# A change to a kernel

A Trainium2 kernel in Tile for eight cores. Each change is traced through the code before it is run; then its result is given, and at the end why.

## The inputs

From the reference program:

~~~python
kernel_name = 'mk_perceiver_d1_seqx_r4_888383'
~~~

The reference program's inputs, by name, type and shape, before any split over the cores:

~~~text
x: bfloat16 [8, 64, 512]
ctx_1024: bfloat16 [8, 1601, 256]
L0_xattn_Wq: bfloat16 [512, 2048]
L0_xattn_Wk: bfloat16 [256, 2048]
L0_xattn_Wv: bfloat16 [256, 2048]
L0_xattn_Wo: bfloat16 [2048, 512]
L0_xattn_gq: bfloat16 [128]
L0_xattn_gk: bfloat16 [128]
L0_attn_w_attn: bfloat16 [512, 1536]
L0_attn_b_attn: bfloat16 [1536]
L0_attn_w_proj: bfloat16 [512, 512]
L0_attn_b_proj: bfloat16 [512]
L0_ffn_w_gate_up: bfloat16 [4096, 512]
L0_ffn_w_proj: bfloat16 [512, 2048]
~~~

## The kernel

This version passes the check below.

~~~python
import concourse.bass as bass
import concourse.tile as tile
from concourse import mybir
from concourse.masks import make_identity
F32 = mybir.dt.float32
BF = mybir.dt.bfloat16
AF = mybir.ActivationFunctionType
ALU = mybir.AluOpType
AX = mybir.AxisListType
ALL = ("core_a", "core_b", "hbm")
NT = 13
SAFE = 40.0
MAN = {mybir.EngineType.PE, mybir.EngineType.Activation, mybir.EngineType.DVE, mybir.EngineType.Pool}
NTOK = 1601
NG = 4
RLAST = NTOK - 12 * 128
def input_shard_spec():
    return {
        "x": (ALL, None, None),
        "ctx_1024": (ALL, None, None),
        "L0_ffn_w_gate_up": (ALL, None),
        "L0_ffn_w_proj": (None, ALL),
    }
def rows(t):
    return 128 if t < NT - 1 else RLAST
def kernel(tc, ins, outs):
    nc = tc.nc
    V, S, P, T, SY = nc.vector, nc.scalar, nc.gpsimd, nc.tensor, nc.sync
    out = outs[0]
    x, ctx = ins["x"], ins["ctx_1024"]
    S.preload_act_table_set("natural_log_exp_and_others")
    with tc.sbuf_pool(name="w", bufs=1) as w, tc.sbuf_pool(name="rot", bufs=2) as rot:
        early_cm = tc.sbuf_pool(name="early", bufs=1)
        early = early_cm.__enter__()
        ct = w.tile([128, NT, 256], BF, name="ct")
        wk = w.tile([128, 2, 2048], BF, name="wk")
        wq = early.tile([128, 4, 2048], BF, name="wq")
        wv = w.tile([128, 2, 2048], BF, name="wv")
        wo = w.tile([128, 16, 512], BF, name="wo")
        wa = w.tile([128, 4, 1536], BF, name="wa")
        wpa = w.tile([128, 4, 512], BF, name="wpa")
        wraw = early.tile([128, 3072], BF, name="wraw")
        xin = w.tile([128, 256], BF, name="xin")
        prow = w.tile([10, 128], BF, name="prow")
        bvB = w.tile([128, 256], BF, name="bvB")
        bpB = w.tile([128, 256], BF, name="bpB")
        wk_src = ins["L0_xattn_Wk"][:, :].rearrange("(k p) n -> p k n", p=128)
        wq_src = ins["L0_xattn_Wq"][:, :].rearrange("(k p) n -> p k n", p=128)
        def ld_wk(g):
            SY.dma_start(out=wk[:, :, g * 512:g * 512 + 512], in_=wk_src[:, :, g * 512:g * 512 + 512])
        def ld_wq(g):
            SY.dma_start(out=wq[:, :, g * 512:g * 512 + 512], in_=wq_src[:, :, g * 512:g * 512 + 512])
        def ld_ct(a, b):
            SY.dma_start(out=ct[:, a:b, :], in_=ctx[0, a * 128:b * 128, :].rearrange("(t p) c -> p t c", p=128))
        S.dma_start(out=wk[:, :, 0:512], in_=wk_src[:, :, 0:512])
        ld_ct(0, 4)
        for hf, eng in enumerate((SY, S)):
            eng.dma_start(out=xin[hf * 64:hf * 64 + 64, :], in_=x[0, :, hf * 256:hf * 256 + 256])
        ld_ct(4, 8)
        ld_wq(0)
        SY.dma_start(out=prow[0:8, :], in_=ins["L0_attn_b_attn"][0:1024].rearrange("(r f) -> r f", f=128))
        SY.dma_start(out=prow[8:9, :], in_=ins["L0_xattn_gq"][:].unsqueeze(0))
        SY.dma_start(out=prow[9:10, :], in_=ins["L0_xattn_gk"][:].unsqueeze(0))
        gqk = w.tile([128, 2, 128], BF, name="gqk")
        for i, nm in enumerate(("L0_xattn_gq", "L0_xattn_gk")):
            SY.dma_start(out=gqk[:, i, :], in_=ins[nm][:].unsqueeze(0).broadcast_to([128, 128]))
        ld_ct(8, 12)
        SY.dma_start(out=ct[0:RLAST, 12, :], in_=ctx[0, 1536:1601, :])
        ld_wk(1)
        ld_wq(1)
        SY.dma_start(out=wraw[:, 0:2048].rearrange("p (r n) -> p r n", r=4), in_=ins["L0_ffn_w_gate_up"][:, :].rearrange("(r p) n -> p r n", p=128))
        SY.dma_start(out=wraw[:, 2048:3072].rearrange("p (r n) -> p r n", r=4), in_=ins["L0_ffn_w_proj"][:, :].rearrange("(r p) n -> p r n", p=128))
        ld_wk(2)
        ld_wq(2)
        ld_wk(3)
        ld_wq(3)
        SY.dma_start(out=wv[:], in_=ins["L0_xattn_Wv"][:, :].rearrange("(k p) n -> p k n", p=128))
        SY.dma_start(out=wo[:], in_=ins["L0_xattn_Wo"][:, :].rearrange("(k p) n -> p k n", p=128))
        SY.dma_start(out=wa[:], in_=ins["L0_attn_w_attn"][:, :].rearrange("(k p) n -> p k n", p=128))
        SY.dma_start(out=wpa[:], in_=ins["L0_attn_w_proj"][:, :].rearrange("(k p) n -> p k n", p=128))
        for hf in range(2):
            SY.dma_start(out=bvB[hf * 64:hf * 64 + 64, :], in_=ins["L0_attn_b_attn"][1024 + hf * 256:1280 + hf * 256].unsqueeze(0).broadcast_to([64, 256]))
            SY.dma_start(out=bpB[hf * 64:hf * 64 + 64, :], in_=ins["L0_attn_b_proj"][hf * 256:hf * 256 + 256].unsqueeze(0).broadcast_to([64, 256]))
        ident = w.tile([128, 128], BF, name="ident")
        identf = w.tile([128, 128], F32, name="identf")
        ones = w.tile([128, 128], BF, name="ones")
        pair = w.tile([128, 128], F32, name="pair")
        eps5 = w.tile([128, 1], F32, name="eps5")
        V.memset(ones[:], 1.0)
        cinv = w.tile([128, 2], BF, name="cinv")
        V.memset(cinv[:, 0:1], 1.0 / 128)
        V.memset(cinv[:, 1:2], 1.0 / 2048)
        c512 = w.tile([128, 128], BF, name="c512")
        V.memset(c512[:], 1.0 / 512)
        V.memset(eps5[:], 1e-5)
        make_identity(nc, identf[:])
        P.tensor_copy(ident[:], identf[:])
        ctT = w.tile([128, 2, NT * 128], BF, name="ctT")
        pcol = w.tile([128, 10], F32, name="pcol")
        gvec = w.tile([128, 1], F32, name="gvec")
        X = xin
        rkA = w.tile([128, NT, 16], F32, name="rkA")
        nC = w.tile([128, 1], F32, name="nC")
        flag = w.tile([128, 1], mybir.dt.int32, name="flag")
        qT = w.tile([128, 16, 64], BF, name="qT")
        OT = w.tile([128, 16, 64], BF, name="OT")
        SH = w.tile([128, 3072], BF, name="SH")
        def ln_sq(src, mv, tag):
            junk = w.tile([128, 256], BF, name="junk" + tag)
            S.activation(junk[:], src, AF.Square, accum_out=mv[:, 1:2])
        def ln_stats(pool, src, mv, tag):
            rs = w.tile([128, 2], F32, name="rs" + tag)
            ps = pool.tile([128, 2], F32, name="lnps" + tag)
            T.matmul(ps[:], pair[:], mv[:], start=True, stop=True)
            V.scalar_tensor_tensor(rs[:, 0:1], ps[:, 0:1], ps[:, 0:1], eps5[:], ALU.mult, ALU.subtract, reverse1=True)
            S.activation(rs[:, 1:2], ps[:, 1:2], AF.Ln, bias=rs[:, 0:1])
            S.activation(rs[:, 1:2], rs[:, 1:2], AF.Exp, scale=-0.5)
            return ps[:, 0:1], rs[:, 1:2]
        def ln_apply(pool, src, mean, rstd, tag):
            xn = w.tile([128, 256], BF, name="xn" + tag)
            xT = w.tile([128, 2, 128], BF, name="xT" + tag)
            V.tensor_scalar(xn[:], src, mean, rstd, ALU.subtract, ALU.mult)
            yield
            pt = pool.tile([128, 2, 128], BF, name="lnpt" + tag)
            for j in range(2):
                T.transpose(pt[:, j, :], xn[:, j * 128:j * 128 + 128], ident[:])
            V.tensor_copy(xT[:], pt[:])
            yield xT
        def ln_center(pool, src, mv, tag, fill, n):
            xn = w.tile([128, 256], BF, name="xn" + tag)
            xT = w.tile([128, 2, 128], BF, name="xT" + tag)
            ps = pool.tile([128, 1], F32, name="lnps" + tag)
            T.matmul(ps[:], pair[:], mv[:], start=True, stop=True)
            V.tensor_scalar(xn[:], src, ps[:], None, ALU.subtract)
            fill(n[0])
            pt = pool.tile([128, 2, 128], BF, name="lnpt" + tag)
            for j in range(2):
                T.transpose(pt[:, j, :], xn[:, j * 128:j * 128 + 128], ident[:])
            V.tensor_copy(xT[:], pt[:])
            fill(n[1])
            xq = w.tile([128, 2, 128], BF, name="xq" + tag)
            S.activation(xq[:], xT[:], AF.Square)
            return xT, xq
        def ln_var(pool, xq, tag):
            pv = pool.tile([128, 65], F32, name="lnv" + tag)
            for kt in range(4):
                T.matmul(pv[:, 0:64], c512[:], xq[:, kt % 2, (kt // 2) * 64:(kt // 2) * 64 + 64], start=kt == 0, stop=kt == 3)
            for hf in range(2):
                for kt in range(4):
                    T.matmul(pv[hf * 64:hf * 64 + 64, 64:65], xq[:, kt % 2, (kt // 2) * 64:(kt // 2) * 64 + 64], c512[:, 0:1], start=kt == 0, stop=kt == 3)
            r = w.tile([128, 65], F32, name="rstd" + tag)
            S.activation(r[:], pv[:], AF.Ln, bias=eps5[:])
            S.activation(r[:], r[:], AF.Exp, scale=-0.5)
            return pv, r
        with tc.psum_pool(name="pA", bufs=1) as pA, tc.manual_schedule(engines=MAN):
            class KP:
                @staticmethod
                def tile(shape, dt, name, tag="K"):
                    return pA.tile(shape, dt, name=name, tag=tag, bufs=3)
            sst = pA.tile([128, NG * NT * 6], F32, name="ss")
            ss = sst[:, 0:NG * NT * 4].rearrange("p (g t h) -> p g t h", g=NG, t=NT)
            dn = sst[:, NG * NT * 4:NG * NT * 6].rearrange("p (g z t) -> p g z t", g=NG, z=2)
            V.memset(sst[:], 1.0)
            V.tensor_scalar(pair[:, 0:64], identf[:, 0:64], 1.0 / 512, None, ALU.mult)
            V.scalar_tensor_tensor(pair[:, 0:64], identf[:, 64:128], 1.0 / 512, pair[:, 0:64], ALU.mult, ALU.add)
            V.tensor_copy(pair[:, 64:128], pair[:, 0:64])
            class SP:
                @staticmethod
                def tile(shape, dt, name):
                    return pA.tile(shape, dt, name=name, tag="sc", bufs=2)
            class MP:
                @staticmethod
                def tile(shape, dt, name, tag="M"):
                    return pA.tile(shape, dt, name=name, tag="M", bufs=1)
            wup = KP.tile([128, 128], F32, name="wup")
            for _ in range(52):
                T.matmul(wup[:, 0:64], ones[:], ones[:, 0:64], start=True, stop=True)
            def ctx_T(b):
                n = 4 if b < 3 else 1
                if b == 0:
                    for hb2 in range(2):
                        pt = KP.tile([128, 2, 256], BF, name="ctp")
                        for t in range(2):
                            for c in range(2):
                                T.transpose(pt[:, c, t * 128:t * 128 + 128], ct[:, hb2 * 2 + t, c * 128:c * 128 + 128], ident[:])
                        V.tensor_copy(ctT[:, :, hb2 * 256:hb2 * 256 + 256], pt[:])
                    return
                pt = SP.tile([128, 2, 512], BF, name="ctp")
                for t in range(n):
                    tt = b * 4 + t
                    for c in range(2):
                        T.transpose(pt[:, c, t * 128:t * 128 + rows(tt)], ct[0:rows(tt), tt, c * 128:c * 128 + 128], ident[0:rows(tt), 0:rows(tt)])
                ncol = 512 if b < 3 else RLAST
                V.tensor_copy(ctT[:, :, b * 512:b * 512 + ncol], pt[:, :, 0:ncol])
            NS = NG * 3
            kTs, kSs, kTt, kSt, prs = {}, {}, {}, {}, {}
            Ut = {}
            def gc(s):
                return s // 3, s % 3
            def k_unit(s, hh, mid=None):
                g, c = gc(s)
                h = g * 4 + hh
                if hh == 0:
                    kTs[s] = rot.tile([128, 4, 512], BF, name="kT", bufs=3)
                    kSs[s] = rot.tile([128, 4, 512], BF, name="kS", bufs=3)
                ps = KP.tile([128, 512], F32, name="kps")
                for a, b in ((0, 256), (256, 512)) if s + hh == 0 else ((0, 512),):
                    for kt in range(2):
                        T.matmul(ps[:, a:b], wk[:, kt, h * 128:h * 128 + 128], ctT[:, kt, c * 512 + a:c * 512 + b], start=kt == 0, stop=kt == 1)
                r = mid and mid()
                (S.copy if hh in (0, 3) else V.tensor_copy)(kTs[s][:, hh, :], ps[:])
                if hh % 2 == 0:
                    P.tensor_tensor(kSs[s][:, hh, :], kTs[s][:, hh, :], kTs[s][:, hh, :], ALU.mult)
                else:
                    S.activation(kSs[s][:, hh, :], kTs[s][:, hh, :], AF.Square)
                return r
            def k_tail(g):
                kTt[g] = rot.tile([128, 4, RLAST], BF, name="kTt", bufs=2)
                kSt[g] = rot.tile([128, 4, RLAST], BF, name="kSt", bufs=2)
                ps = KP.tile([128, 4, RLAST], F32, name="kps4")
                for hh in range(4):
                    h = g * 4 + hh
                    for kt in range(2):
                        T.matmul(ps[:, hh, :], wk[:, kt, h * 128:h * 128 + 128], ctT[:, kt, 1536:NTOK], start=kt == 0, stop=kt == 1)
                V.tensor_copy(kTt[g][:], ps[:])
                P.tensor_tensor(kSt[g][:], kTt[g][:], kTt[g][:], ALU.mult)
            def tiles(s):
                g, c = gc(s)
                return list(range(c * 4, c * 4 + (5 if c == 2 else 4)))
            def kslice(main, tail, s, t, hh):
                g, c = gc(s)
                if t == 12:
                    return tail[g][:, hh, :]
                return main[s][:, hh, (t % 4) * 128:(t % 4) * 128 + 128]
            def sumsq(s):
                g, c = gc(s)
                for t in tiles(s):
                    for hh in range(4):
                        T.matmul(ss[0:rows(t), g, t, hh:hh + 1], kslice(kSs, kSt, s, t, hh), cinv[:, 0:1], start=True, stop=True)
            def rk(s):
                g, c = gc(s)
                n = len(tiles(s))
                r = rkA[:, c * 4:c * 4 + n, g * 4:g * 4 + 4]
                S.activation(r, ss[:, g, c * 4:c * 4 + n], AF.Ln, bias=eps5[:])
                S.activation(r, r, AF.Exp, scale=-0.5)
            sps = {}
            def score(s, j):
                g, c = gc(s)
                ts = [12] if j == 2 else [c * 4 + j * 2, c * 4 + j * 2 + 1]
                n, r = len(ts), rows(ts[0])
                if j == 0:
                    prs[s] = rot.tile([128, 5, 256], BF, name="pr", bufs=5)
                sc = pA.tile([128, 2, 4, 64], F32, name="sc", tag="sc", bufs=2)
                for u, t in enumerate(ts):
                    for hh in range(4):
                        T.matmul(sc[0:r, u, hh, :], kslice(kTs, kTt, s, t, hh), qT[:, g * 4 + hh, :], start=True, stop=True)
                sp = rot.tile([128, 2, 4, 64], F32, name="sp", bufs=3)
                V.tensor_tensor(sp[0:r, 0:n], sc[0:r, 0:n],
                                rkA[0:r, ts[0]:ts[0] + n, g * 4:g * 4 + 4].unsqueeze(3).broadcast_to([r, n, 4, 64]), ALU.mult)
                sps[s, j] = (sp, n, r)
            def expo(s, j):
                sp, n, r = sps[s, j]
                S.activation(prs[s][0:r, j * 2:j * 2 + n, :], sp[0:r, 0:n].rearrange("p u h q -> p u (h q)"), AF.Exp, bias=nC[0:r])
            def umm(s, j0, j1):
                g, c = gc(s)
                if c == 0 and j0 == 0:
                    Ut[g] = pA.tile([128, 2, 256], F32, name="U", tag="U", bufs=1)
                for j in range(j0, min(j1, len(tiles(s)))):
                    t = tiles(s)[j]
                    r = rows(t)
                    for c2 in range(2):
                        T.matmul(Ut[g][:, c2, :], ct[0:r, t, c2 * 128:c2 * 128 + 128], prs[s][0:r, j, :], start=t == 0 and c2 == 0, stop=t == NT - 1, skip_group_check=True)
            Usd, abd = {}, {}
            def dens(s):
                g, c = gc(s)
                for j, t in enumerate(tiles(s)):
                    for z in range(2):
                        T.matmul(dn[:, g, z, t:t + 1], prs[s][0:rows(t), j, z * 128:z * 128 + 128], ones[0:rows(t), 0:1], start=True, stop=True)
            def fin_u(g):
                Us = Usd[g] = rot.tile([128, 2, 256], BF, name="Us")
                V.tensor_copy(Us[:], Ut[g][:])
            def fin_den(g):
                rd = rot.tile([128, 2], F32, name="rd")
                dg = rot.tile([128, 2, 128], BF, name="dg")
                V.tensor_reduce(rd[:], dn[:, g], AX.X, ALU.add)
                V.reciprocal(rd[:], rd[:])
                P.tensor_tensor(dg[:], identf[:].unsqueeze(1).broadcast_to([128, 2, 128]), rd[:].unsqueeze(2).broadcast_to([128, 2, 128]), ALU.mult)
                abd[g] = dg
            rbd = {}
            def fin_rb(g, pool=MP):
                rb = pool.tile([128, 4, 64], F32, name="rb")
                T.matmul(rb[:].rearrange("p h q -> p (h q)"), ones[:], abd[g][:].rearrange("p z m -> p (z m)"), start=True, stop=True)
                rbd[g] = rot.tile([128, 4, 64], F32, name="rbs")
                S.copy(rbd[g][:], rb[:])
            def fin_o(g, n=1):
                po = MP.tile([128, 4, 64], F32, name="po")
                for hh in range(4):
                    h = g * 4 + hh
                    for c in range(2):
                        T.matmul(po[:, hh, :], wv[:, c, h * 128:h * 128 + 128], Usd[g][:, c, hh * 64:hh * 64 + 64], start=c == 0, stop=c == 1)
                for i in range(n):
                    hs = slice(i * 4 // n, (i + 1) * 4 // n)
                    V.tensor_tensor(OT[:, g * 4 + hs.start:g * 4 + hs.stop, :], po[:, hs], rbd[g][:, hs], ALU.mult)
            rb3 = []
            def den3(s, j0, j1):
                g, c = gc(s)
                for j in range(j0, min(j1, len(tiles(s)))):
                    t = tiles(s)[j]
                    T.matmul(rb3[0][:], ones[0:rows(t), :], prs[s][0:rows(t), j, :], start=t == 0, stop=t == NT - 1)
            def fin_rb3():
                rbd[NG - 1] = rot.tile([128, 4, 64], F32, name="rbs")
                r = rbd[NG - 1][:].rearrange("p h q -> p (h q)")
                S.activation(r, rb3[0][:], AF.Ln)
                S.activation(r, r, AF.Exp, scale=-1.0)
            def fin_x(g):
                for hh in range(4):
                    h = g * 4 + hh
                    for hf in range(2):
                        T.matmul(px[hf * 64:hf * 64 + 64, :], OT[:, h, :], wo[:, h, hf * 256:hf * 256 + 256], start=h == 0, stop=h == 15)
            qd = {}
            def q_a(g):
                pq = MP.tile([128, 256], F32, name="pq")
                for hh in range(4):
                    h = g * 4 + hh
                    for kt in range(4):
                        T.matmul(pq[:, hh * 64:hh * 64 + 64], wq[:, kt, h * 128:h * 128 + 128], xT1[:, kt % 2, (kt // 2) * 64:(kt // 2) * 64 + 64], start=kt == 0, stop=kt == 3)
                qs = rot.tile([128, 256], BF, name="qs")
                qr = rot.tile([128, 256], F32, name="qr")
                if g:
                    S.activation(qs[:], pq[:], AF.Square)
                V.tensor_scalar(qr[:], pq[:], gvec[:], None, ALU.mult)
                if not g:
                    S.activation(qs[:], pq[:], AF.Square)
                qd[g] = (qs, qr)
            def q_b(g):
                qs, qr = qd[g]
                p2 = MP.tile([128, 256], F32, name="p2")
                T.matmul(p2[:], ones[:], qs[:], start=True, stop=True)
                lq = rot.tile([128, 256], F32, name="lq")
                S.activation(lq[:], p2[:], AF.Ln, bias=eps5[:], scale=1.0 / 128)
                S.activation(lq[:], lq[:], AF.Exp, scale=-0.5)
                qd[g] = (qr, lq)
            def q_c(g):
                qr, lq = qd[g]
                V.tensor_tensor(qT[:, g * 4:g * 4 + 4, :].rearrange("p h q -> p (h q)"), qr[:], lq[:], ALU.mult)
            wr3 = wraw[:].rearrange("p (g e) -> p g e", e=64)
            sm = w.tile([128, 48], F32, name="sm")
            scb = w.tile([128, 48], BF, name="scb")
            rsc = w.tile([128, 48], F32, name="rsc")
            tq = early.tile([128, 3072], BF, name="tq")
            t2q = early.tile([128, 3072], BF, name="t2q")
            ptq = early.tile([128, 3072], BF, name="ptq")
            tq3 = tq[:].rearrange("p (g e) -> p g e", e=64)
            NQ, QG = 8, 6
            def q_scale(i):
                gs = slice(i * QG, i * QG + QG)
                V.tensor_reduce(sm[:, gs], wr3[:, gs, :], AX.X, ALU.add, apply_absolute_value=True)
            def q_div(i):
                gs = slice(i * QG, i * QG + QG)
                V.tensor_scalar(scb[:, gs], sm[:, gs], 1.0 / 64, 1e-8, ALU.mult, ALU.max)
                V.reciprocal(rsc[:, gs], scb[:, gs])
                P.tensor_tensor(tq3[:, gs, :], wr3[:, gs, :], rsc[:, gs].unsqueeze(2).broadcast_to([128, QG, 64]), ALU.mult)
            def q_cmp(i):
                cs = slice(i * QG * 64, (i + 1) * QG * 64)
                V.tensor_scalar(t2q[:, cs], tq[:, cs], -0.5, -1.0, ALU.is_lt, ALU.mult)
                V.tensor_scalar(ptq[:, cs], tq[:, cs], 0.5, None, ALU.is_gt)
            def q_mul(i):
                gs = slice(i * QG, i * QG + QG)
                cs = slice(i * QG * 64, (i + 1) * QG * 64)
                V.tensor_tensor(tq[:, cs], ptq[:, cs], t2q[:, cs], ALU.add)
                P.tensor_tensor(tq3[:, gs, :], tq3[:, gs, :], scb[:, gs].unsqueeze(2).broadcast_to([128, QG, 64]), ALU.mult)
            qwork = [(f, k - lag) for k in range(NQ + 3) for lag, f in enumerate((q_scale, q_div, q_cmp, q_mul)) if 0 <= k - lag < NQ]
            def q_piece():
                if qwork:
                    f, i = qwork.pop(0)
                    f(i)
            def quant_T(b):
                pt = MP.tile([128, 8, 128], BF, name="wtp")
                for i in range(8):
                    if b < 2:
                        kt, rt = b * 2 + i // 4, i % 4
                        src = tq[:, rt * 512 + kt * 128:rt * 512 + kt * 128 + 128]
                    else:
                        ht, dt = i // 4, i % 4
                        src = tq[:, 2048 + dt * 256 + ht * 128:2048 + dt * 256 + ht * 128 + 128]
                    T.transpose(pt[:, i, :], src, ident[:])
                V.tensor_copy(SH[:, b * 1024:b * 1024 + 1024], pt[:].rearrange("p i q -> p (i q)"))
            mv1 = w.tile([128, 2], F32, name="mv1")
            ctx_T(0)
            ln_sq(X[:], mv1, "1")
            for _ in range(8):
                T.matmul(wup[:, 0:64], ones[:], ones[:, 0:64], start=True, stop=True)
            V.tensor_reduce(mv1[:, 0:1], X[:], AX.X, ALU.add)
            maskf = w.tile([64, 128], F32, name="maskf")
            maskb = w.tile([64, 128], BF, name="maskb")
            P.memset(maskf[:], 0.0)
            for r in range(2):
                P.affine_select(out=maskf[:, r * 64:r * 64 + 64], in_=maskf[:, r * 64:r * 64 + 64], compare_op=ALU.is_ge, fill=-1e30, base=0, pattern=[[-1, 64]], channel_multiplier=1)
            P.tensor_copy(maskb[:], maskf[:])
            px = None
            for s in range(NS):
                g, c = gc(s)
                nq = (0, 0, 0, 0) if not 3 <= s <= 9 else (0, 1, 0, 1) if c == 2 else (1, 2, 1, 2)
                k_unit(s, 0)
                if s == 0:
                    mean1, rstd1 = ln_stats(MP, X[:], mv1, "1")
                if s >= 2:
                    score(s - 2, 0)
                for _ in range(nq[0]):
                    q_piece()
                k_unit(s, 1)
                if s == 0:
                    ln1 = ln_apply(SP, X[:], mean1, rstd1, "1")
                    next(ln1)
                    ctx_T(1)
                if s == 1:
                    q_b(0)
                    gg = early.tile([128, 128], F32, name="gg")
                    V.tensor_tensor(gg[:], gqk[:, 0, :], gqk[:, 1, :], ALU.mult)
                if c == 1 and g:
                    q_c(g)
                if s >= 4:
                    dens(s - 4)
                if s >= 1:
                    sumsq(s - 1)
                    rk(s - 1)
                if s >= 3:
                    umm(s - 3, 0, 2)
                for _ in range(nq[1]):
                    q_piece()
                if s == 10:
                    quant_T(0)
                r = k_unit(s, 2, (lambda: next(ln1)) if s == 0 else None)
                if s == 0:
                    xT1 = r
                    pp = pA.tile([128, 10], BF, name="pp", tag="U", bufs=1)
                    T.transpose(pp[:], prow[:], ident[0:10, 0:10])
                    V.tensor_copy(pcol[:], pp[:])
                    V.scalar_tensor_tensor(gvec[:], pcol[:, 8:9], 128.0 ** -0.5, pcol[:, 9:10], ALU.mult, ALU.mult)
                if s == 1:
                    q_c(0)
                    V.tensor_reduce(nC[:], gg[:], AX.X, ALU.max, apply_absolute_value=True)
                if c == 0 and s:
                    q_b(g)
                if s in (7, 11):
                    fin_rb((s - 7) // 4)
                if s >= 2:
                    score(s - 2, 1)
                    expo(s - 2, 0)
                if s >= 3:
                    umm(s - 3, 2, 5)
                for _ in range(nq[2]):
                    q_piece()
                if s == 10:
                    quant_T(1)
                if s == 1:
                    ctx_T(2)
                if c == 2:
                    k_tail(g)
                k_unit(s, 3)
                if s >= 2:
                    expo(s - 2, 1)
                    if (s - 2) % 3 == 2:
                        score(s - 2, 2)
                        expo(s - 2, 2)
                if s == 1:
                    ctx_T(3)
                if s == 0:
                    q_a(0)
                if c == 1 and g + 1 < NG:
                    q_a(g + 1)
                if s >= 3 and (s - 3) % 3 == 2:
                    fin_u((s - 3) // 3)
                if s >= 4 and (s - 4) % 3 == 2:
                    fin_den((s - 4) // 3)
                for _ in range(nq[3]):
                    q_piece()
                if s == 10:
                    quant_T(2)
                if s in (8, 11):
                    fin_o(s // 3 - 2)
                if s == 1:
                    V.tensor_scalar(nC[:], nC[:], -(128.0 ** 0.5), None, ALU.mult)
                if s == 2:
                    V.tensor_scalar(flag[:], nC[:], -SAFE, None, ALU.is_lt)
                if s == 3:
                    unsafe = nc.values_load(flag[0:1, 0:1], min_val=0, max_val=1)
                if s == 10:
                    early_cm.__exit__(None, None, None)
                    late_cm = tc.sbuf_pool(name="late", bufs=1, reuse_waits="tile")
                    late = late_cm.__enter__()
                    G = late.tile([128, 8, 3072], BF, name="G")
                    M = late.tile([128, 8, 256], BF, name="M")
                    gcm = tc.collective(replica_groups=[list(range(8))], shared_outs=[G[:]], sems=1)
                    gcc = gcm.__enter__()
                    gcc.remote_dma_broadcast_einops(G[:], SH[:], remote_sem=gcc.sems[0], repeat="R p f -> S p R f")
            L = NS - 1
            px = KP.tile([128, 256], F32, name="px")
            rb3.append(KP.tile([128, 256], F32, name="rb3"))
            score(L - 1, 0)
            dens(L - 3)
            sumsq(L)
            rk(L)
            score(L - 1, 1)
            expo(L - 1, 0)
            umm(L - 2, 0, 2)
            score(L, 0)
            expo(L - 1, 1)
            umm(L - 2, 2, 5)
            den3(L - 2, 0, 4)
            score(L, 1)
            expo(L, 0)
            umm(L - 1, 0, 2)
            score(L, 2)
            expo(L, 1)
            expo(L, 2)
            fin_den(NG - 2)
            den3(L - 1, 0, 2)
            umm(L - 1, 2, 5)
            den3(L - 1, 2, 4)
            umm(L, 0, 2)
            den3(L, 0, 2)
            fin_x(0)
            umm(L, 2, 5)
            den3(L, 2, 5)
            fin_rb(NG - 2, KP)
            fin_rb3()
            fin_u(NG - 1)
            fin_o(NG - 2)
            fin_x(1)
            fin_o(NG - 1, 2)
            fin_x(2)
            fin_x(NG - 1)
            with tc.If(unsafe != 0):
                nm = w.tile([64, 3], F32, name="nm")
                xacc = rot.tile([64, 2, 256], F32, name="xacc", tag="sp", bufs=3)
                V.memset(xacc[:], 0.0)
                Uh = w.tile([128, 2, 64], BF, name="Uh")
                with tc.For_i(0, 16) as h:
                    kTh = rot.tile([128, NTOK], BF, name="kTh", tag="kT", bufs=3)
                    prow2 = rot.tile([64, NTOK], BF, name="prow2", tag="kT", bufs=3)
                    st = rot.tile([128, NT, 64], F32, name="st", tag="kS", bufs=3)
                    PTh = rot.tile([128, NT, 64], BF, name="PTh", tag="kT", bufs=3)
                    srow = [rot.tile([64, 1024], F32, name="srow%d" % i, tag="kS", bufs=3) for i in range(2)]
                    for b in range(4):
                        n = 512 if b < 3 else RLAST
                        ps = pA.tile([128, 512], F32, name="kh", tag="sc", bufs=2)
                        for kt in range(2):
                            T.matmul(ps[:, 0:n], wk[:, kt, bass.ds(h * 128, 128)], ctT[:, kt, b * 512:b * 512 + n], start=kt == 0, stop=kt == 1)
                        V.tensor_copy(kTh[:, b * 512:b * 512 + n], ps[:, 0:n])
                    for t in range(NT):
                        r = rows(t)
                        ps = pA.tile([128, 64], F32, name="sh", tag="sc", bufs=2)
                        T.matmul(ps[0:r, :], kTh[:, t * 128:t * 128 + r], qT[:, bass.ds(h, 1), :].rearrange("p o q -> p (o q)"), start=True, stop=True)
                        V.tensor_scalar(st[0:r, t, :], ps[0:r, :], rkA[0:r, t, bass.ds(h, 1)], None, ALU.mult)
                    for b in range(4):
                        n = 512 if b < 3 else RLAST
                        ps = pA.tile([64, 512], F32, name="sr", tag="sc", bufs=2)
                        for t in range(b * 4, min(b * 4 + 4, NT)):
                            T.transpose(ps[:, (t % 4) * 128:(t % 4) * 128 + rows(t)], st[0:rows(t), t, :], identf[0:rows(t), 0:rows(t)])
                        V.tensor_copy(srow[b // 2][:, b % 2 * 512:b % 2 * 512 + n], ps[:, 0:n])
                    for i, n in enumerate((1024, NTOK - 1024)):
                        V.tensor_reduce(nm[:, i:i + 1], srow[i][:, 0:n], AX.X, ALU.max)
                    V.tensor_tensor(nm[:, 0:1], nm[:, 0:1], nm[:, 1:2], ALU.max)
                    V.tensor_scalar(nm[:, 0:1], nm[:, 0:1], -1.0, None, ALU.mult)
                    for i, n in enumerate((1024, NTOK - 1024)):
                        S.activation(prow2[:, i * 1024:i * 1024 + n], srow[i][:, 0:n], AF.Exp, bias=nm[:, 0:1], accum_out=nm[:, 1 + i:2 + i])
                    V.tensor_tensor(nm[:, 1:2], nm[:, 1:2], nm[:, 2:3], ALU.add)
                    V.reciprocal(nm[:, 2:3], nm[:, 1:2])
                    V.tensor_scalar(prow2[:, 0:NTOK], prow2[:, 0:NTOK], nm[:, 2:3], None, ALU.mult)
                    pt = pA.tile([128, NT, 64], BF, name="pth", tag="sc", bufs=2)
                    for t in range(NT):
                        T.transpose(pt[0:rows(t), t, :], prow2[:, t * 128:t * 128 + rows(t)], ident[0:64, 0:64])
                    V.tensor_copy(PTh[:, 0:12, :], pt[:, 0:12, :])
                    V.tensor_copy(PTh[0:RLAST, 12, :], pt[0:RLAST, 12, :])
                    pu = pA.tile([128, 2, 64], F32, name="puh", tag="U", bufs=1)
                    for c2 in range(2):
                        for t in range(NT):
                            T.matmul(pu[:, c2, :], ct[0:rows(t), t, c2 * 128:c2 * 128 + 128], PTh[0:rows(t), t, :], start=t == 0, stop=t == NT - 1)
                    V.tensor_copy(Uh[:], pu[:])
                    po = MP.tile([128, 64], F32, name="poh")
                    for c2 in range(2):
                        T.matmul(po[:], wv[:, c2, bass.ds(h * 128, 128)], Uh[:, c2, :], start=c2 == 0, stop=c2 == 1)
                    V.tensor_copy(OT[:, bass.ds(h, 1), :], po[:].unsqueeze(1))
                    pxh = pA.tile([64, 2, 256], F32, name="pxh", tag="U", bufs=1)
                    for hf in range(2):
                        T.matmul(pxh[:, hf, :], OT[:, bass.ds(h, 1), :].rearrange("p o q -> p (o q)"), wo[:, bass.ds(h, 1), hf * 256:hf * 256 + 256].rearrange("p o f -> p (o f)"), start=True, stop=True)
                    V.tensor_tensor(xacc[:], xacc[:], pxh[:], ALU.add)
                for hf in range(2):
                    V.tensor_copy(px[hf * 64:hf * 64 + 64, :], xacc[:, hf, :])
            x1 = w.tile([128, 256], F32, name="x1")
            mv2 = w.tile([128, 1], F32, name="mv2")
            V.scalar_tensor_tensor(x1[:], px[:], 1.0, X[:], ALU.mult, ALU.add, accum_out=mv2[:, 0:1])
        with tc.psum_pool(name="pB", bufs=1, reuse_waits="tile") as pB, tc.manual_schedule(engines=MAN):
            class KB:
                @staticmethod
                def tile(shape, dt, name, tag="K"):
                    return pB.tile(shape, dt, name=name, tag=tag, bufs=3)
            warm = pB.tile([128, 128], F32, name="warm")
            def fill(n):
                for _ in range(n):
                    T.matmul(warm[:], ones[:], ones[:], start=True, stop=True)
            pS = pB.tile([128, 4, 512], F32, name="pS")
            fill(5)
            xT2, xq2 = ln_center(KB, x1[:], mv2, "2", fill, (5, 0))
            for i in range(4):
                for par in range(2):
                    T.matmul(pS[par * 64:par * 64 + 64, i, 0:128], ident[0:64, 0:64], maskb[:], start=True, stop=False, skip_group_check=True)
            x1b = w.tile([128, 256], F32, name="x1b")
            P.tensor_tensor(x1b[:], x1[:], bpB[:], ALU.add)
            def xs(xT, kt):
                return xT[:, kt % 2, (kt // 2) * 64:(kt // 2) * 64 + 64]
            qk = w.tile([128, 2, 4, 64], BF, name="qk")
            bqB = w.tile([128, 4, 64], BF, name="bqB")
            P.tensor_copy(bqB[:], pcol[:, 0:4].unsqueeze(2).broadcast_to([128, 4, 64]))
            pqk = [KB.tile([128, 4, 64], F32, name="pqk%d" % z) for z in range(2)]
            for z in range(2):
                for c in range(4):
                    ch = z * 4 + c
                    for kt in range(4):
                        T.matmul(pqk[z][:, c, :], wa[:, kt, ch * 128:ch * 128 + 128], xs(xT2, kt), start=kt == 0, stop=kt == 3)
                if z == 0:
                    pvr2, rst2 = ln_var(KB, xq2, "2")
            rB2 = rst2[:, 0:64].unsqueeze(1).broadcast_to([128, 4, 64])
            V.tensor_tensor(qk[:, 1], pqk[1][:], rB2, ALU.mult)
            V.tensor_tensor(qk[:, 0], pqk[0][:], rB2, ALU.mult)
            pv = KB.tile([128, 256], F32, name="pv")
            for kt in range(4):
                for hf in range(2):
                    T.matmul(pv[hf * 64:hf * 64 + 64, :], xs(xT2, kt), wa[:, kt, 1024 + hf * 256:1280 + hf * 256], start=kt == 0, stop=kt == 3)
            fill(3)
            for z, c, i in [(z, c, i) for z in range(2) for c in range(4) for i in range(4)]:
                    qs = (bqB, qk[:, 0])[z]
                    par, cc2 = c % 2, c // 2
                    T.matmul(pS[par * 64:par * 64 + 64, i, cc2 * 64:cc2 * 64 + 64], qs[32 * i:32 * i + 32, c, :], qk[32 * i:32 * i + 32, 1, c, :], start=False, stop=z == 1, skip_group_check=True)
            fill(18)
            vs = w.tile([128, 8, 33], BF, name="vs")
            P.memset(vs[:, :, 32:33], 1.0)
            mx = w.tile([128, 4, 2], F32, name="mx")
            sm2 = w.tile([128, 4, 2, 64], F32, name="sm2")
            pn = w.tile([128, 4, 128], BF, name="pn")
            PT = w.tile([128, 4, 128], BF, name="PT")
            pO = [pS[:, i, 256:388].rearrange("p (i d) -> p i d", d=33) for i in range(2)]
            I2 = [slice(0, 2), slice(2, 4)]
            for i2 in I2:
                V.tensor_reduce(mx[:, i2], pS[:, i2, 0:128].rearrange("p i (c k) -> p i c k", c=2), AX.X, ALU.max)
            for i2 in I2:
                V.tensor_tensor(sm2[:, i2], pS[:, i2, 0:128].rearrange("p i (c k) -> p i c k", c=2), mx[:, i2].unsqueeze(3).broadcast_to([128, 2, 2, 64]), ALU.subtract)
                S.activation(pn[:, i2, :], sm2[:, i2].rearrange("p i c k -> p i (c k)"), AF.Exp, scale=32.0 ** -0.5)
            V.scalar_tensor_tensor(vs[:, :, 0:32], pv[:].rearrange("p (h d) -> p h d", d=32), rst2[:, 64:65], bvB[:].rearrange("p (h d) -> p h d", d=32), ALU.mult, ALU.add)
            for b in range(2):
                i2 = slice(b * 2, b * 2 + 2)
                pT = KB.tile([128, 2, 128], BF, name="pT")
                for i in range(2):
                    T.transpose(pT[:, i, :], pn[:, b * 2 + i, :], ident[:])
                V.tensor_copy(PT[:, i2, :], pT[:])
                fill(5 if b == 0 else 0)
            for i in range(4):
                for par in range(2):
                    for cc2 in range(2):
                        h = 4 * (2 * cc2 + par) + i
                        T.matmul(pO[cc2][par * 64:par * 64 + 64, i, :], PT[cc2 * 64:cc2 * 64 + 64, i, par * 64:par * 64 + 64], vs[cc2 * 64:cc2 * 64 + 64, h % 8, :], start=True, stop=True)
            fill(9)
            rd2 = w.tile([128, 2, 4], F32, name="rd2")
            on = w.tile([128, 2, 4, 32], BF, name="on")
            AT = w.tile([128, 2, 128], BF, name="AT")
            paT = [KB.tile([128, 128], BF, name="paT%d" % i) for i in range(2)]
            for cc2 in range(2):
                V.reciprocal(rd2[:, cc2], pO[cc2][:, :, 32])
                V.tensor_tensor(on[:, cc2], pO[cc2][:, :, 0:32], rd2[:, cc2].unsqueeze(2).broadcast_to([128, 4, 32]), ALU.mult)
                T.transpose(paT[cc2][:], on[:, cc2].rearrange("p i d -> p (i d)"), ident[:])
            py = KB.tile([128, 256], F32, name="py")
            for cc2 in range(2):
                V.tensor_copy(AT[:, cc2, :], paT[cc2][:])
                fill(3)
                for c in range(2 * cc2, 2 * cc2 + 2):
                    for hf in range(2):
                        T.matmul(py[hf * 64:hf * 64 + 64, :], AT[:, c // 2, (c % 2) * 64:(c % 2) * 64 + 64], wpa[:, c, hf * 256:hf * 256 + 256], start=c == 0, stop=c == 3)
            x2 = w.tile([128, 256], F32, name="x2")
            mv3 = w.tile([128, 1], F32, name="mv3")
            V.scalar_tensor_tensor(x2[:], py[:], 1.0, x1b[:], ALU.mult, ALU.add, accum_out=mv3[:, 0:1])
            fill(5)
            xT3, xq3 = ln_center(KB, x2[:], mv3, "3", fill, (5, 5))
            gcc.wait_inc(gcc.sems[0], 16, acquire=[G[:]])
            gcm.__exit__(None, None, None)
        with tc.psum_pool(name="pC", bufs=1, reuse_waits="tile") as pC, tc.manual_schedule(engines=MAN):
            py2 = pC.tile([128, 256], F32, name="py2")
            pz = pC.tile([128, 1], F32, name="pz")
            hb = w.tile([128, 16, 64], BF, name="hb")
            hq = w.tile([128, 16, 64], BF, name="hq")
            def down(b):
                for c in range(b * 4, b * 4 + 4):
                    for hf in range(2):
                        T.matmul(py2[hf * 64:hf * 64 + 64, :], hb[:, c, :], G[:, c // 2, 2048 + (c % 2) * 512 + hf * 256:2048 + (c % 2) * 512 + hf * 256 + 256], start=c == 0, stop=c == 15)
            def ssq(b):
                for c in range(b * 4, b * 4 + 4):
                    for hf in range(2):
                        T.matmul(pz[hf * 64:hf * 64 + 64, :], hq[:, c, :], cinv[:, 1:2], start=c == 0, stop=c == 15)
            pgs = [pC.tile([128, 2, 4, 64], F32, name="pg%d" % i) for i in range(2)]
            pus = [pC.tile([128, 2, 4, 64], F32, name="pu%d" % i) for i in range(3)]
            def gu(pt, z, b):
                for c in range(4):
                    for kt in range(4):
                        T.matmul(pt[:, c, :], G[:, z * 4 + b, kt * 512 + c * 128:kt * 512 + c * 128 + 128], xs(xT3, kt), start=kt == 0, stop=kt == 3)
            for b in range(4):
                gu(pgs[b // 2][:, b % 2], 0, b)
                if b == 0:
                    pvr3, rst3 = ln_var(pC, xq3, "3")
                    S.preload_act_table_set("silu_and_others")
                    epv = w.tile([128, 1], F32, name="epv")
                    V.tensor_scalar(epv[:], pvr3[:, 64:65], 1e-5, 1.1920929e-07, ALU.add, ALU.mult)
                if b % 2:
                    bs = slice(b * 4 - 4, b * 4 + 4)
                    V.tensor_tensor(hq[:, bs, :], pgs[b // 2][:].rearrange("p b c q -> p (b c) q"), rst3[:, 0:64].unsqueeze(1).broadcast_to([128, 8, 64]), ALU.mult)
                    S.activation(hb[:, bs, :], hq[:, bs, :], AF.Silu)
            S.preload_act_table_set("natural_log_exp_and_others")
            def hid(b0, n, pu):
                bs = slice(b0 * 4, b0 * 4 + n * 4)
                V.tensor_tensor(hb[:, bs, :], hb[:, bs, :], pu, ALU.mult)
                (P if b0 == 0 else V).tensor_tensor(hq[:, bs, :], hb[:, bs, :], hb[:, bs, :], ALU.mult)
            gu(pus[0][:, 0], 1, 0)
            gu(pus[0][:, 1], 1, 1)
            hid(0, 2, pus[0][:].rearrange("p b c q -> p (b c) q"))
            for b in (2, 3):
                gu(pus[b - 1][:, 0], 1, b)
                hid(b, 1, pus[b - 1][:, 0])
            for b in range(3):
                down(b)
            for b in range(4):
                ssq(b)
            down(3)
            iv = w.tile([128, 1], F32, name="iv")
            S.activation(iv[:], pz[:], AF.Ln, bias=epv[:])
            S.activation(iv[:], iv[:], AF.Exp, scale=-0.5)
            fin = w.tile([128, 256], BF, name="fin")
            V.scalar_tensor_tensor(fin[:], py2[:], iv[:], x2[:], ALU.mult, ALU.add)
        with tc.collective(replica_groups=[list(range(8))], shared_outs=[M[:]], sems=2) as cc:
            for hf in range(2):
                ps = slice(hf * 64, hf * 64 + 64)
                cc.remote_dma_broadcast_einops(M[ps], fin[ps], remote_sem=cc.sems[hf], repeat="R p f -> S p R f")
            for hf in range(2):
                cc.wait_inc(cc.sems[hf], 16, acquire=[M[hf * 64:hf * 64 + 64]])
        for hf, eng in enumerate((SY, S)):
            eng.dma_start(out=out[:, :, hf * 256:hf * 256 + 256].rearrange("r q f -> q r f"), in_=M[hf * 64:hf * 64 + 64])
        late_cm.__exit__(None, None, None)
~~~

## The check

Each version is built for the chip and then run in the instruction-level simulator with its race detector on. The run must end, and the outputs must be finite and agree with the reference within bounds. A version can fail by a data race, a semaphore race, a deadlock, NaN or inf, wrong values, a read of memory that it has not written, or a refusal by the build. The simulator fills memory that was never written with NaN and refuses most reads of bytes that still belong to an earlier tile. Tile gives a tile its slot at its first write; tiles of one tag take their slots in the order in which the code first writes them, while other ready work may be reordered; a deadlock over slots is found when the kernel is built.

## Change 1, to the kernel above

~~~diff
--- before.py
+++ after.py
@@ -1,7 +1,9 @@
 import concourse.bass as bass
 import concourse.tile as tile
 from concourse import mybir
+from concourse.libnrt import PhysicalAddress, logical_to_physical_core_id
 from concourse.masks import make_identity
+from concourse.replica_groups import get_dma_mask_from_physical
 F32 = mybir.dt.float32
 BF = mybir.dt.bfloat16
 AF = mybir.ActivationFunctionType
@@ -734,12 +736,15 @@
             S.activation(iv[:], iv[:], AF.Exp, scale=-0.5)
             fin = w.tile([128, 256], BF, name="fin")
             V.scalar_tensor_tensor(fin[:], py2[:], iv[:], x2[:], ALU.mult, ALU.add)
-        with tc.collective(replica_groups=[list(range(8))], shared_outs=[M[:]], sems=2) as cc:
-            for hf in range(2):
-                ps = slice(hf * 64, hf * 64 + 64)
-                cc.remote_dma_broadcast_einops(M[ps], fin[ps], remote_sem=cc.sems[hf], repeat="R p f -> S p R f")
-            for hf in range(2):
-                cc.wait_inc(cc.sems[hf], 16, acquire=[M[hf * 64:hf * 64 + 64]])
+        with tc.collective(replica_groups=[list(range(8))], shared_outs=[M[:]], sems=1) as cc:
+            for arm in tc.SwitchCoreId([mybir.EngineType.Pool]):
+                r = arm.logical % 8
+                phys = [logical_to_physical_core_id(arm.logical - r + i, arm.node_id_4) for i in range(8)]
+                masks = [get_dma_mask_from_physical(p, phys[0]) for p in phys]
+                root = PhysicalAddress.from_phys(phys[0], node_id=arm.node_id_4)
+                cc.remote_dma(M[:, r, :], fin[:], remote_sem=cc.sems[0], pid=root.pnc, routing_id=root.rid, dma_engine_mask=masks[r])
+                if r == 0:
+                    cc.wait_inc(cc.sems[0], sum(m.bit_count() for m in masks), acquire=[M[:]])
         for hf, eng in enumerate((SY, S)):
             eng.dma_start(out=out[:, :, hf * 256:hf * 256 + 256].rearrange("r q f -> q r f"), in_=M[hf * 64:hf * 64 + 64])
         late_cm.__exit__(None, None, None)
~~~

### Trace

1. The diff, hunk by hunk.
 - Hunk 1 adds three names: `PhysicalAddress`, `logical_to_physical_core_id`, `get_dma_mask_from_physical`. No buffer is touched.
 - Hunk 2 opens the closing collective with `sems=1` where it had 2. It drops both `remote_dma_broadcast_einops` calls and both `wait_inc(cc.sems[hf], 16, ...)`. In their place comes a per-core switch on Pool. Each arm sends `fin[:]` to `M[:, r, :]` at `root`, and only the arm with `r == 0` waits.
 - The two output DMAs that read `M` and the `late_cm` exit are unchanged. No PSUM bank or pool tag changes.

2. Shapes of the new send. `M` is `[128, 8, 256]` bf16, so `M[:, r, :]` is `[128, 256]`, which is 512 bytes per partition at byte offset 512·r. `fin` is `[128, 256]` bf16. For r = 0 the bytes are 0..511, for r = 3 they are 1536..2047, and for r = 7 they are 3584..4095. Index 7 is the last of eight, so nothing goes out of bounds. The dtypes agree and both sides lie in SBUF, so the transfer needs neither a cast nor a PSUM access.

3. Does the layout in `M` stay the same? The removed call used `repeat="R p f -> S p R f"`, which places rank R's rows at index R of the middle dimension. The new destination index is r = `arm.logical % 8`. On the root, slot r holds rank r's `fin`, and the output DMA with `"r q f -> q r f"` finds the same order. On core 0 the values are therefore the same as before.

4. Do two senders overlap on the root? The eight slots are disjoint 512-byte runs, and each slot has one sender. No two writes meet.

5. The semaphore count on the root. `masks` has eight entries, one per sender p towards `phys[0]`, and sender r uses `masks[r]`. The wait asks for `sum(m.bit_count() for m in masks)`. If each engine of a sender's mask posts one increment, the root gets exactly that sum. The Trainium skill (DMA: Bandwidth & Descriptors) says that each participating engine's last descriptor is a strongly ordered +1, and that only the full count means all data has landed. The wait takes the full sum over all senders, so no later sender's increments can stand in for an earlier sender's missing ones. The old figure of 16 fits eight senders with two engines each. How `remote_dma` counts increments under a mask is not printed, so this rests on the mask expression alone. It is consistent.

6. Does the read on the root follow the wait? The acquire names `M[:]`, all 4096 bytes per partition. Both output DMAs, on SY and S, read `M[hf * 64:hf * 64 + 64]` after the block, so the tracked dependency runs from the acquire to both reads. Merging two semaphores into one costs some overlap between the halves and loses no ordering, because one wait covers both partition halves.

7. Is `fin` ready before the send? The producer is `V.scalar_tensor_tensor(fin[:], ...)`, and the send reads `fin[:]` whole inside a Pool arm. Tile tracks that read after write. Nothing rewrites `fin` later, so a late send has nothing to lose.

8. Can a sender write into the root's `M` too early? `M` belongs to `late`, which reuses the space after `early`. `shared_outs=[M[:]]` is still passed to the collective, as it was for the broadcast, and that declaration is what the ready handshake serves. The root also has its own G gather to finish, with `gcc.wait_inc(gcc.sems[0], 16, ...)` well before. The bytes of `M` lie apart from `G`, so `G`'s readers in `down` are not disturbed.

9. Now the cores that are not root. Take core 3, so r = 3. Its arm issues one `remote_dma`, whose destination is core 0 through `pid=root.pnc, routing_id=root.rid`. `if r == 0` is false when its arm is traced, so it has no wait. Who writes core 3's own `M`? The removed broadcast delivered all eight slots to every core (the `S` in `"R p f -> S p R f"`). After the change every sender names `phys[0]`, with p = 0, 3 and 7 alike. No other line of the kernel writes `M`: the only mentions are `late.tile(...)`, `shared_outs`, the send, the acquire and the output read. Core 3's `M` gets no write at all.

10. Is the read on core 3 guarded? The lines `for hf, eng in enumerate((SY, S)): eng.dma_start(out=out[...], in_=M[hf * 64:hf * 64 + 64])` stand outside the switch, so every core runs them. Cores 1 to 7 read 128 × 4096 bytes that nobody has delivered and store them to `out`. This happens on every schedule.

11. What do those bytes hold? Per partition, `G` takes 8·3072·2 = 49152 bytes, then `M` takes 4096. The `early` tiles are `wq` 16384, `wraw`, `tq`, `t2q` and `ptq` at 6144 each (24576), and `gg` 512, in total 41472. If `late` starts where `early` did and places `G` first, `M` begins at 49152, past the old tiles, in memory that was never written and is filled with NaN. With another placement the bytes would still belong to an earlier tile, and such a read is refused. Both are a read of unwritten or stale memory. The exact addresses are not printed.

12. Could the missing wait also be a race or a hang on cores 1 to 7? No increments go to their `cc.sems[0]`, and they wait on none, so they run on freely. With no writer to their `M`, there is no second access to race with. A hang is not indicated.

13. Could the result still be accepted? Only if the non-root outputs are ignored and a copy of unwritten bytes is tolerated. The printed check speaks of the outputs being finite and of reads of memory that the version has not written, and it makes no exception for cores other than 0.

14. Weighing. The root's path closes on the full-sum wait with `acquire=[M[:]]`. The other seven cores lose both the delivery and the wait yet keep the read of `M`. That fault is certain and comes at the output DMAs. NaN in the output would be its consequence, so the unwritten read ranks first. The forecast is a failure by reading memory never written, with the remaining doubt on whether only core 0's result counts.

Verdict before the run: it reads memory that it has not written, or goes out of bounds (chance of passing: 27 in 100).

### Result

The version read memory that it had not written, or went out of bounds.

~~~text
concourse.bass_interp.WorkerFailure: Worker process crashed during simulation: 3 (exit code 1), 7 (exit code 1), 8 (exit code 1)
Worker 3 raised RuntimeError: Attempt to read data for sbuf tensor M_1425 (id: 127) accessed memory that's uninitialized
(The other workers' errors are in this exception's `raised`, and on stderr.)
~~~

## Trying a fix

Steps 9 and 10 found it: "sbuf tensor M_1425" is the `M` that the two closing DMAs read on every core, while all eight sends name `phys[0]`. Workers 3, 7 and 8 crashed, more than the one receiving core could explain; only the message of worker 3 is printed.

~~~diff
--- before.py
+++ after.py
@@ -746,5 +746,5 @@
                 if r == 0:
                     cc.wait_inc(cc.sems[0], sum(m.bit_count() for m in masks), acquire=[M[:]])
-        for hf, eng in enumerate((SY, S)):
-            eng.dma_start(out=out[:, :, hf * 256:hf * 256 + 256].rearrange("r q f -> q r f"), in_=M[hf * 64:hf * 64 + 64])
+                    for hf in range(2):
+                        P.dma_start(out=out[:, :, hf * 256:hf * 256 + 256].rearrange("r q f -> q r f"), in_=M[hf * 64:hf * 64 + 64])
         late_cm.__exit__(None, None, None)
~~~

The two stores now exist only in the arm of `r == 0`, whose count covers all eight senders, so no core reads an undelivered `M`. They go out on Pool, the engine the switch covers. Cores 1 to 7 now leave `out` unwritten; if the check compares their outputs too, this fails by NaN. A second risk is the read of `M` before the collective closes. The gather stays aimed at one root. Chance of passing: 52 in 100.

The patched version passed the check.

The run confirms that the fault goes once only core 0 reads `M`; the patched version was not run on a chip. The patch cures the fault and keeps the gather to one root. It gives up the stores on cores 1 to 7, whose outputs are likely not compared, and the split of the two stores over SY and S, since both now go out on Pool. No run tested that move alone.

## Why change 1 failed

A receive buffer may be read only on a core where the bytes read have been written, by a sender or by that core itself; an announced count delivers nothing. This comes from the message together with the code. In the kernel before the change, the push with `repeat="R p f -> S p R f"` filled all eight slots on every core. The join pads the other arms up to the root's count, so the reads after it were released on cores 1 to 7 as well.

On a chip (not run) those cores would copy leftover bytes into outputs that the patched version leaves unwritten; on core 0 the sends fill all eight slots in both versions.

The trace in hindsight. Steps 9 and 10 decided it. Step 12's "they wait on none" is false: the output DMAs after the join wait for the largest announced count, which the join pads on cores 1 to 7. Step 14's "lose both the delivery and the wait" repeats it; only the delivery is lost. Step 1's "only the arm with `r == 0` waits" has the same root: `cc.wait_inc` in that arm only announces a count and holds no engine, and the later reads of `M` do the waiting, on every core. Step 11's sums stand: `G` 49152 bytes, `early` 41472. The message settles its open choice as never-written bytes. Step 13 left open whether the other outputs count; the patched version stores nothing there and passes, which suggests that they do not. Step 5 rested on `remote_dma` counting by mask, which is not printed.

To carry over. When a broadcast is narrowed to a send to one root, list for every other core who still writes the receive buffer, and check whether a read placed after the per-core switch still runs there.
